# Per-batch projection hand-offs, earlier adjacency prefetch, and a reordered final-hop sum with its store on the scalar queue

A Trainium2 kernel in raw Bass, reviewed for correctness before it was run.

## The reference

~~~python
import numpy as np
import jax
import jax.numpy as jnp
def _softmax(x, axis=-1):
    return jax.nn.softmax(x, axis=axis)
def _gelu(x):
    return jax.nn.gelu(x, approximate=True)
def _silu(x):
    return jax.nn.silu(x)
def _sigmoid(x):
    return jax.nn.sigmoid(x)
def _layernorm(x, axis=-1, eps=1e-5):
    m = jnp.mean(x, axis=axis, keepdims=True)
    v = jnp.var(x, axis=axis, keepdims=True)
    return (x - m) / jnp.sqrt(v + eps)
def _scatter_add(tgt, idx, src, axis=0):
    return tgt.at[idx].add(src)
def _segment_sum(src, seg, n):
    return jax.ops.segment_sum(src, seg, n)
kernel_name = 'mk_adj_preln_d1_adj_128_31e29c'
def setup_inputs(seed: int = 0):
    np.random.seed(seed)
    _w = jnp.asarray
    def _rec_inputs():
        import jax
        import jax.numpy as jnp
        _gk = jax.random.key(seed)
        x = -0.0002928 + 1 * jax.random.normal(jax.random.fold_in(_gk, 1), (8, 2048, 128), jnp.float32)
        _a = jax.random.bernoulli(jax.random.fold_in(_gk, 2), 0.00195312, (2048, 2048))
        _a = jnp.logical_or(_a, jnp.swapaxes(_a, -1, -2))
        _a = jnp.logical_or(_a, jnp.eye(2048, dtype=bool))
        _af = _a.astype(jnp.float32)
        _af = _af * jax.random.uniform(jax.random.fold_in(_gk, 3), (2048, 2048), jnp.float32, 0.05, 0.0846872)
        adj = _af
        return x, adj
    x, adj = _rec_inputs()
    def _L0_gnn_setup():
        import jax, jax.numpy as jnp
        import numpy as np
        from jax import lax
        CONV_ORDER = 3
        def _chebyshev(adj, x, order):
            def step(carry, _):
                nxt = jnp.einsum('ij,bjc->bic', adj, carry)
                return (nxt, nxt)
            _, xs = lax.scan(step, x, None, length=order)
            return jnp.moveaxis(xs, 0, -1)
        key = jax.random.key(seed)
        k1, k2, k3, k4 = jax.random.split(key, 4)
        B, E, C_in, C_out, K, n_adjs = (8, 4096, 128, 128, CONV_ORDER, 2)
        x_1 = jax.random.normal(k1, (B, E, C_in), dtype=jnp.float32)
        adj0 = jax.random.normal(k2, (E, E), dtype=jnp.float32) / np.sqrt(E)
        adj1 = jax.random.normal(k3, (E, E), dtype=jnp.float32) / np.sqrt(E)
        kdim = K * n_adjs + 1
        std = 1.414 * np.sqrt(2.0 / float((C_in + C_out) * kdim))
        weight_1 = std * jax.random.normal(k4, (C_in, C_out, kdim), dtype=jnp.float32)
        return {'x_1': x_1, 'adj0': adj0, 'adj1': adj1, 'weight_1': weight_1}
    _L0_gnn_all = _L0_gnn_setup()
    _L0_gnn_in = {k: v for k, v in _L0_gnn_all.items() if k in ('weight_1', )}
    del _L0_gnn_all
    return {
        "x": x,
        "adj": adj,
        "L0_gnn_weight_1": _L0_gnn_in["weight_1"],
    }
def reference(x, adj, L0_gnn_weight_1):
    import jax
    import jax.numpy as jnp
    def _L0_gnn_ref(x_1, adj0, adj1, weight_1):
        import jax, jax.numpy as jnp
        import numpy as np
        from jax import lax
        CONV_ORDER = 3
        def _chebyshev(adj, x, order):
            def step(carry, _):
                nxt = jnp.einsum('ij,bjc->bic', adj, carry)
                return (nxt, nxt)
            _, xs = lax.scan(step, x, None, length=order)
            return jnp.moveaxis(xs, 0, -1)
        parts = [x_1[..., None], _chebyshev(adj0, x_1, CONV_ORDER), _chebyshev(adj1, x_1, CONV_ORDER)]
        x_all = jnp.concatenate(parts, axis=3)
        y_1 = jnp.einsum('bnik,iok->bno', x_all, weight_1)
        return y_1
    h = jnp.maximum(_layernorm(x, axis=-1), 0.0)
    x = x + _L0_gnn_ref(h, adj, adj, L0_gnn_weight_1)
    return x
_drawn_inputs = setup_inputs
def setup_inputs(seed=0):
    import zlib
    import numpy as np
    out = dict(_drawn_inputs(seed))
    spreads = {}
    factors = {}
    for name, (base, spread) in spreads.items():
        noise = np.random.default_rng([zlib.crc32(name.encode()), seed]).standard_normal(out[name].shape)
        drawn = base * np.exp(spread * noise) if base else spread * noise
        out[name] = jnp.asarray(drawn.astype(out[name].dtype))
    for name, factor in factors.items():
        out[name] = (out[name] * factor).astype(out[name].dtype)
    return out
~~~

## The kernel before

This version passed the check below.

~~~python
from contextlib import ExitStack
import concourse.bass as bass
import concourse.mybir as mybir
P = 128
B, N, C = 8, 2048, 128
NB = N // P
HB = B // 2
W = HB * C
PW = W // 2
TERMS = 4
HOPS = 3
STAGES = 2 * HOPS
PAIRS = NB // 2
CH = NB * P // 2
EPS = 1e-5
F32 = mybir.dt.float32
F32R = mybir.dt.float32r
ALU = mybir.AluOpType
ACT = mybir.ActivationFunctionType
def build(nc, x, adj, weight, out):
    ctx = ExitStack()
    with ctx:
        def sb(name, shape, dt=F32):
            return ctx.enter_context(nc.sbuf_tensor(name, shape, dt))
        def pb(name, shape):
            return ctx.enter_context(nc.psum_tensor(name, shape, F32))
        def sem(name):
            return ctx.enter_context(nc.semaphore(name))
        def sems(name):
            return [sem(f"{name}{slot}") for slot in range(2)]
        spill = nc.dram_tensor("y_spill", [2 * NB, P, 3 * W], F32, kind="Internal").ap()
        u_hi = sb("u_hi", [P, 2, NB, W], F32R)
        u_lo = sb("u_lo", [P, 2, NB, W], F32R)
        a_raw = sb("a_raw", [P, 2, CH])
        a_hi = sb("a_hi", [P, 2, NB * P], F32R)
        a_lo = sb("a_lo", [P, 2, NB * P], F32R)
        y_in = sb("y_in", [P, 2, W])
        x_res = sb("x_res", [P, 2, W])
        u_sum = sb("u_sum", [P, W])
        x_in = sb("x_in", [P, 2, W])
        x_norm = sb("x_norm", [P, 2, W])
        ht_hi = sb("ht_hi", [P, 2, PW], F32R)
        ht_lo = sb("ht_lo", [P, 2, PW], F32R)
        y_out = sb("y_out", [P, 2, 3 * W])
        v_hi = sb("v_hi", [P, TERMS * C], F32R)
        v_lo = sb("v_lo", [P, TERMS * C], F32R)
        ident = sb("ident", [P, P])
        bn = sb("bn", [P, HB, 6])
        mean_var = sb("mean_var", [P, HB, 2])
        std = sb("std", [P, HB])
        rstd = sb("rstd", [P, HB])
        eps = sb("eps", [P, 1])
        eps_std = sb("eps_std", [P, 1])
        w_raw = y_out[:, 0, :]
        ps_hop = [pb(f"ps_hop{s}", [P, W]) for s in range(2)]
        ps_turn = [pb(f"ps_turn{s}", [P, 512]) for s in range(2)]
        ps_proj = [pb(f"ps_proj{s}", [P, 2, TERMS * C]) for s in range(2)]
        w_landed = sem("w_landed")
        w_summed = sem("w_summed")
        v_hi_ready = sem("v_hi_ready")
        v_ready = sem("v_ready")
        ident_zero = sem("ident_zero")
        ident_ready = sem("ident_ready")
        eps_ready = sem("eps_ready")
        x_landed = sems("x_landed")
        bn_ready = sem("bn_ready")
        stats_ready = sem("stats_ready")
        std_ready = sem("std_ready")
        rstd_ready = sem("rstd_ready")
        norm_ready = sems("norm_ready")
        centred = sem("centred")
        norm2_ready = sems("norm2_ready")
        turned = sems("turned")
        ht_hi_ready = sems("ht_hi_ready")
        ht_ready = sems("ht_ready")
        projected = sems("projected")
        proj_hi_ready = sems("proj_hi_ready")
        proj_ready = sems("proj_ready")
        spilled = sems("spilled")
        a_landed = sems("a_landed")
        a_hi_ready = sems("a_hi_ready")
        a_ready = sems("a_ready")
        hop_done = sems("hop_done")
        y_landed = sems("y_landed")
        res_landed = sems("res_landed")
        summed = sems("summed")
        u_hi_ready = sem("u_hi_ready")
        u_ready = sem("u_ready")
        out_ready = sems("out_ready")
        stored = sem("stored")
        def final(s):
            return s % HOPS == HOPS - 1
        def inner_before(s):
            return NB * (s - s // HOPS)
        def ds(start, size):
            return bass.ds(start, size)
        def rows(tensor, copy, ib):
            return tensor[:, copy, ds(ib, 1), :].rearrange("p a w -> p (a w)")
        def pair_rows(tensor, copy, ib, w):
            return tensor[:, copy, ds(ib, 1), w * PW:(w + 1) * PW].rearrange("p a (b c) -> p (a b) c", b=2)
        def pair_terms(v, w):
            return y_out[:, v, :].rearrange("p (k q b c) -> p k q b c", k=3, q=2, b=2)[:, :, w]
        block = ctx.enter_context(nc.Block())
        @block.sync
        def _(sp):
            def load_x(unit, v, turn):
                if turn is not None:
                    sp.wait_ge(norm_ready[v], turn)
                    sp.wait_ge(norm2_ready[v], turn)
                sp.dma_start(x_in[:, v, :], x[ds(unit, 1), :, :].rearrange("a p w -> (a p) w")
                             ).then_inc(x_landed[v], 16)
            def load_a(ib, u, turn):
                for c in range(2):
                    if turn is not None:
                        sp.wait_ge(a_ready[u], 2 * turn + c + 1)
                    sp.dma_start(a_raw[:, c, :],
                                 adj[ds(ib, 1), :, c * CH:(c + 1) * CH].rearrange("a p w -> (a p) w")
                                 ).then_inc(a_landed[c], 16)
            def load_y(s, ib, u):
                k = HOPS - 1 - s % HOPS
                unit = NB * (s // HOPS) + ib
                sp.dma_start(y_in[:, u, :],
                             spill[ds(unit, 1), :, k * W:(k + 1) * W].rearrange("a p w -> (a p) w")
                             ).then_inc(y_landed[u], 16)
                if final(s):
                    sp.dma_start(x_res[:, u, :], x[ds(unit, 1), :, :].rearrange("a p w -> (a p) w")
                                 ).then_inc(res_landed[u], 16)
            load_x(0, 0, None)
            sp.dma_start(w_raw[:, 0:7 * C], weight).then_inc(w_landed, 16)
            load_x(1, 1, None)
            load_a(0, 0, None)
            with sp.Fori(0, PAIRS) as i:
                for v in range(2):
                    load_x(2 * i + 2 + v, v, i + 1)
            load_x(NB + 2, 0, PAIRS + 1)
            for s in range(STAGES):
                n0 = PAIRS * s
                proj = s == HOPS - 1
                if s % HOPS == 0:
                    for v in range(2):
                        sp.wait_ge(spilled[v], 16 * PAIRS * (s // HOPS + 1))
                if s == 0:
                    load_y(s, 0, 0)
                if final(s):
                    sp.wait_ge(summed[1], n0)
                def turn(i, rest):
                    n = n0 + i
                    for u in range(2):
                        if u == 0:
                            nxt = (s, 2 * i + 1)
                        elif rest:
                            nxt = (s, 2 * i + 2)
                        elif s < STAGES - 1:
                            nxt = (s + 1, 0)
                        else:
                            break
                        load_a(nxt[1], u, n)
                        if nxt[0] % HOPS == 0 and nxt[0] != s:
                            for v in range(2):
                                sp.wait_ge(spilled[v], 16 * PAIRS * (nxt[0] // HOPS + 1))
                        if final(s) and s == nxt[0]:
                            sp.wait_ge(out_ready[1 - u], PAIRS * (s // HOPS) + i + u)
                        elif not (u == 0 and isinstance(n, int) and n == 0):
                            sp.wait_ge(summed[1 - u], n + u)
                        load_y(*nxt, 1 - u)
                        if proj and (rest > 1 or (rest == 1 and u == 0)):
                            load_x(NB + 2 * i + 3 + u, 1 - u, PAIRS + i + 1 + u)
                ahead = 2 if proj else 1
                with sp.Fori(0, PAIRS - ahead) as i:
                    turn(i, ahead)
                for rest in reversed(range(ahead)):
                    turn(PAIRS - 1 - rest, rest)
        @block.gpsimd
        def _(pool):
            nc.gpsimd.memset(ident[:], 0.0).then_inc(ident_zero, 1)
            nc.gpsimd.memset(eps[:], EPS).then_inc(eps_ready, 1)
            pool.wait_ge(ident_zero, 1)
            nc.gpsimd.affine_select(out=ident[:], in_=ident[:], compare_op=ALU.not_equal, fill=1.0,
                                    base=0, pattern=[[-1, P]], channel_multiplier=1
                                    ).then_inc(ident_ready, 1)
            def store_y(unit, v):
                for w in range(2):
                    pool.wait_ge(proj_hi_ready[w], unit + 1)
                pool.dma_start(spill[ds(unit, 1), :, :].rearrange("a p w -> (a p) w"),
                               y_out[:, v, :]).then_inc(spilled[v], 16)
            def store_out(unit, u, m):
                pool.wait_ge(out_ready[u], m + 1)
                pool.dma_start(out[ds(unit, 1), :, :].rearrange("a p w -> (a p) w"),
                               u_sum[:]).then_inc(stored, 16)
            def normalise(unit, v, turn):
                cols = slice(PW, 2 * PW)
                by_batch = "p (b c) -> p b c"
                x_batches = x_in[:, v, cols].rearrange(by_batch, b=2)
                norm_batches = x_norm[:, v, cols].rearrange(by_batch, b=2)
                if not (isinstance(turn, int) and turn == 0):
                    pool.wait_ge(turned[1], unit - 1)
                pool.wait_ge(rstd_ready, unit + 1)
                nc.gpsimd.tensor_tensor(norm_batches, x_batches,
                                        mean_var[:, 2:4, 0:1].to_broadcast([P, 2, C]),
                                        ALU.subtract).then_inc(centred, 1)
                pool.wait_ge(centred, unit + 1)
                nc.gpsimd.tensor_tensor(norm_batches, norm_batches,
                                        rstd[:, 2:4].rearrange("p (b a) -> p b a", a=1).to_broadcast([P, 2, C]),
                                        ALU.mult).then_inc(norm2_ready[v], 1)
            def first_split_lo():
                for c in range(2):
                    cols = slice(c * CH, (c + 1) * CH)
                    pool.wait_ge(a_hi_ready[0], c + 1)
                    nc.gpsimd.tensor_tensor(a_lo[:, 0, cols], a_raw[:, c, :],
                                            a_hi[:, 0, cols].bitcast(F32), ALU.subtract
                                            ).then_inc(a_ready[0], 1)
            def project_turn(i):
                for v in range(2):
                    normalise(2 * i + v + 2, v, i + 1)
                    store_y(2 * i + v, v)
            normalise(0, 0, 0)
            normalise(1, 1, 0)
            with pool.Fori(0, PAIRS // 2) as i:
                project_turn(i)
            first_split_lo()
            with pool.Fori(PAIRS // 2, PAIRS) as i:
                project_turn(i)
            def last_hop_turn(i, last):
                for v in range(2):
                    if not last:
                        normalise(NB + 2 * i + v + 2, v, PAIRS + i + 1)
                    store_out(2 * i + v, v, i)
                    store_y(NB + 2 * i + v, v)
            with pool.Fori(0, PAIRS - 1) as i:
                last_hop_turn(i, False)
            last_hop_turn(PAIRS - 1, True)
            with pool.Fori(0, PAIRS) as i:
                for v in range(2):
                    store_out(NB + 2 * i + v, v, PAIRS + i)
            pool.wait_ge(stored, 16 * 2 * NB)
        @block.tensor
        def _(pe):
            def turn_pair(w, unit, v, turn):
                pe.wait_ge((norm_ready, norm2_ready)[w][v], turn + 1)
                pe.wait_ge(ht_ready[w], unit)
                for b in range(2):
                    last = nc.tensor.transpose(ps_turn[w][:, b * P:(b + 1) * P],
                                               x_norm[:, v, w * PW + b * C:w * PW + (b + 1) * C], ident[:])
                last.then_inc(turned[w], 1)
            def project(w, unit):
                pe.wait_ge(ht_ready[w], unit + 1)
                pe.wait_ge(proj_ready[w], unit)
                for b in range(2):
                    cols = slice(b * P, (b + 1) * P)
                    for n, (h, v) in enumerate(((ht_hi, v_lo), (ht_hi, v_hi), (ht_lo, v_hi))):
                        last = nc.tensor.matmul(ps_proj[w][:, b, :], h[:, w, cols], v[:],
                                                start=n == 0, stop=n == 2)
                last.then_inc(projected[w], 1)
            def hop(s, u, n):
                r = s % 2
                pe.wait_ge(summed[u], n)
                for jb in range(NB):
                    if jb in (0, NB // 2):
                        pe.wait_ge(a_ready[u], 2 * n + 1 + jb // (NB // 2))
                    if jb in (0, NB - 2, NB - 1):
                        rows = NB - 2 if jb == 0 else jb + 1
                        if s % HOPS:
                            pe.wait_ge(u_ready, inner_before(s) - NB + rows)
                        else:
                            for w in range(2):
                                pe.wait_ge(proj_ready[w], NB * (s // HOPS) + rows)
                    cols = slice(jb * P, (jb + 1) * P)
                    nc.tensor.matmul(ps_hop[u][:], a_hi[:, u, cols], u_lo[:, r, jb, :],
                                     start=jb == 0, stop=False)
                    nc.tensor.matmul(ps_hop[u][:], a_hi[:, u, cols], u_hi[:, r, jb, :],
                                     start=False, stop=False)
                    last = nc.tensor.matmul(ps_hop[u][:], a_lo[:, u, cols], u_hi[:, r, jb, :],
                                            start=False, stop=jb == NB - 1)
                last.then_inc(hop_done[u], 1)
            pe.wait_ge(ident_ready, 1)
            turn_pair(0, 0, 0, 0)
            turn_pair(1, 0, 0, 0)
            pe.wait_ge(v_ready, 1)
            with pe.Fori(0, PAIRS) as i:
                for v in range(2):
                    for w in range(2):
                        turn_pair(w, 2 * i + v + 1, 1 - v, i + v)
                        project(w, 2 * i + v)
            for s in range(STAGES):
                if s != HOPS - 1:
                    with pe.Fori(0, PAIRS) as i:
                        for u in range(2):
                            hop(s, u, PAIRS * s + i)
                    continue
                def turn(i, last):
                    for u in range(2):
                        unit = NB + 2 * i + u
                        hop(s, u, PAIRS * s + i)
                        for w in range(2):
                            project(w, unit)
                        if not (last and u == 1):
                            for w in range(2):
                                turn_pair(w, unit + 1, 1 - u, PAIRS + i + u)
                with pe.Fori(0, PAIRS - 1) as i:
                    turn(i, False)
                turn(PAIRS - 1, True)
        @block.scalar
        def _(act):
            def relu_turned(w, unit):
                act.wait_ge(turned[w], unit + 1)
                act.wait_ge(projected[w], unit)
                nc.scalar.activation(ht_hi[:, w, :], ps_turn[w][:, 0:PW], ACT.Relu
                                     ).then_inc(ht_hi_ready[w], 1)
            def std_dev(unit):
                act.wait_ge(stats_ready, unit + 1)
                nc.scalar.activation(std[:], mean_var[:, :, 1], ACT.Sqrt, bias=eps[:]
                                     ).then_inc(std_ready, 1)
            def proj_hi(write, ib, w, unit, v, turn):
                act.wait_ge(projected[w], unit + 1)
                nc.scalar.activation(pair_rows(u_hi, write, ib, w), ps_proj[w][:, :, 3 * C:4 * C], ACT.Copy)
                act.wait_ge(spilled[v], 16 * turn)
                nc.scalar.activation(pair_terms(v, w), ps_proj[w][:, :, 0:3 * C].rearrange(
                    "p b (k c) -> p k b c", k=3), ACT.Copy).then_inc(proj_hi_ready[w], 1)
            def split_hi(u, n):
                act.wait_ge(hop_done[u], n)
                for c in range(2):
                    blocks = 2 * n + u + 1
                    act.wait_ge(a_landed[c], 16 * blocks)
                    nc.scalar.activation(a_hi[:, u, c * CH:(c + 1) * CH], a_raw[:, c, :], ACT.Copy
                                         ).then_inc(a_hi_ready[u], 1)
            def hop_hi(s, u, n, ib):
                act.wait_ge(summed[u], n + 1)
                nc.scalar.activation(rows(u_hi, (s + 1) % 2, ib), u_sum[:], ACT.Copy
                                     ).then_inc(u_hi_ready, 1)
            act.wait_ge(eps_ready, 1)
            nc.scalar.activation(eps_std[:], eps[:], ACT.Sqrt)
            std_dev(0)
            act.wait_ge(w_summed, 1)
            nc.scalar.activation(v_hi[:], w_raw[:, 0:TERMS * C], ACT.Copy).then_inc(v_hi_ready, 1)
            std_dev(1)
            relu_turned(0, 0)
            relu_turned(1, 0)
            def project_turn(i):
                for v in range(2):
                    unit = 2 * i + v
                    std_dev(unit + 2)
                    for w in range(2):
                        relu_turned(w, unit + 1)
                        proj_hi(0, unit, w, unit, v, i)
            with act.Fori(0, PAIRS // 2) as i:
                project_turn(i)
            split_hi(0, 0)
            with act.Fori(PAIRS // 2, PAIRS) as i:
                project_turn(i)
            for s in range(STAGES):
                proj = s == HOPS - 1
                def turn(i, last):
                    n = PAIRS * s + i
                    for u in range(2):
                        ib = 2 * i + u
                        unit = NB + ib
                        end = last and u == 1
                        if proj and not last:
                            std_dev(unit + 2)
                        if not (s == STAGES - 1 and end):
                            split_hi(1 - u, n + u)
                        if not final(s):
                            hop_hi(s, u, n, ib)
                        if proj:
                            for w in range(2):
                                proj_hi((s + 1) % 2, ib, w, unit, u, PAIRS + i)
                            if not end:
                                for w in range(2):
                                    relu_turned(w, unit + 1)
                if final(s):
                    with act.Fori(0, PAIRS - 1) as i:
                        turn(i, False)
                    turn(PAIRS - 1, True)
                else:
                    with act.Fori(0, PAIRS) as i:
                        turn(i, False)
        @block.vector
        def _(dve):
            def batch_stats(unit, v, turn):
                dve.wait_ge(x_landed[v], 16 * (turn + 1))
                dve.wait_ge(stats_ready, unit)
                for b in range(HB):
                    last = nc.vector.bn_stats(bn[:, b, :], x_in[:, v, b * C:(b + 1) * C])
                last.then_inc(bn_ready, 1)
            def mean_and_var():
                for b in range(HB):
                    last = nc.vector.bn_aggr(mean_var[:, b, :], bn[:, b, :])
                last.then_inc(stats_ready, 1)
            def for_mean_and_var(unit, v, turn):
                dve.wait_ge(bn_ready, unit + 1)
                dve.wait_ge(norm_ready[1 - v], turn + v)
                dve.wait_ge(norm2_ready[1 - v], turn + v)
            def normalise(unit, v, turn):
                dve.wait_ge(std_ready, unit + 1)
                nc.vector.reciprocal(rstd[:], std[:]).then_inc(rstd_ready, 1)
                if not (isinstance(turn, int) and turn == 0):
                    dve.wait_ge(turned[0], unit - 1)
                dve.wait_ge(rstd_ready, unit + 1)
                for b in range(2):
                    cols = slice(b * C, (b + 1) * C)
                    last = nc.vector.tensor_scalar(x_norm[:, v, cols], x_in[:, v, cols],
                                                   mean_var[:, b, 0:1], rstd[:, b:b + 1],
                                                   ALU.subtract, ALU.mult)
                last.then_inc(norm_ready[v], 1)
            def turned_lo(w, unit):
                dve.wait_ge(ht_hi_ready[w], unit + 1)
                nc.vector.scalar_tensor_tensor(out=ht_lo[:, w, :], in0=ps_turn[w][:, 0:PW], scalar=0.0,
                                               in1=ht_hi[:, w, :].bitcast(F32), op0=ALU.max,
                                               op1=ALU.subtract).then_inc(ht_ready[w], 1)
            def proj_lo(write, ib, w, unit):
                dve.wait_ge(proj_hi_ready[w], unit + 1)
                nc.vector.tensor_tensor(pair_rows(u_lo, write, ib, w), ps_proj[w][:, :, 3 * C:4 * C],
                                        pair_rows(u_hi, write, ib, w).bitcast(F32), ALU.subtract
                                        ).then_inc(proj_ready[w], 1)
            def split_lo(u, n):
                for c in range(2):
                    cols = slice(c * CH, (c + 1) * CH)
                    dve.wait_ge(a_hi_ready[u], 2 * n + c + 1)
                    nc.vector.tensor_tensor(a_lo[:, u, cols], a_raw[:, c, :],
                                            a_hi[:, u, cols].bitcast(F32), ALU.subtract
                                            ).then_inc(a_ready[u], 1)
            def hop_sum(s, u, n, ib):
                dve.wait_ge(hop_done[u], n + 1)
                dve.wait_ge(y_landed[u], 16 * (n + 1))
                if final(s):
                    dve.wait_ge(stored, 16 * (NB * (s // HOPS) + ib))
                else:
                    dve.wait_ge(u_ready, inner_before(s) + ib)
                nc.vector.tensor_tensor(u_sum[:], ps_hop[u][:], y_in[:, u, :], ALU.add
                                        ).then_inc(summed[u], 1)
                if final(s):
                    m = n - PAIRS * s + PAIRS * (s // HOPS)
                    dve.wait_ge(res_landed[u], 16 * (m + 1))
                    dve.wait_ge(summed[u], n + 1)
                    nc.vector.tensor_tensor(u_sum[:], u_sum[:], x_res[:, u, :], ALU.add
                                            ).then_inc(out_ready[u], 1)
                else:
                    dve.wait_ge(u_hi_ready, inner_before(s) + ib + 1)
                    nc.vector.tensor_tensor(rows(u_lo, (s + 1) % 2, ib), u_sum[:],
                                            rows(u_hi, (s + 1) % 2, ib).bitcast(F32), ALU.subtract
                                            ).then_inc(u_ready, 1)
            batch_stats(0, 0, 0)
            dve.wait_ge(bn_ready, 1)
            mean_and_var()
            dve.wait_ge(w_landed, 16)
            nc.vector.tensor_tensor(w_raw[:, C:4 * C], w_raw[:, C:4 * C], w_raw[:, 4 * C:7 * C], ALU.add
                                    ).then_inc(w_summed, 1)
            normalise(0, 0, 0)
            dve.wait_ge(v_hi_ready, 1)
            nc.vector.tensor_tensor(v_lo[:], w_raw[:, 0:4 * C], v_hi[:].bitcast(F32), ALU.subtract
                                    ).then_inc(v_ready, 1)
            batch_stats(1, 1, 0)
            for_mean_and_var(1, 1, 0)
            mean_and_var()
            turned_lo(0, 0)
            normalise(1, 1, 0)
            batch_stats(2, 0, 1)
            for_mean_and_var(2, 0, 1)
            turned_lo(1, 0)
            mean_and_var()
            def project_turn(i):
                for v in range(2):
                    unit = 2 * i + v
                    turned_lo(0, unit + 1)
                    normalise(unit + 2, v, i + 1)
                    proj_lo(0, unit, 0, unit)
                    batch_stats(unit + 3, 1 - v, i + 1 + v)
                    for_mean_and_var(unit + 3, 1 - v, i + 1 + v)
                    turned_lo(1, unit + 1)
                    mean_and_var()
                    proj_lo(0, unit, 1, unit)
            with dve.Fori(0, PAIRS) as i:
                project_turn(i)
            for s in range(STAGES):
                proj = s == HOPS - 1
                if final(s):
                    dve.wait_ge(u_ready, inner_before(s))
                if s == HOPS:
                    dve.wait_ge(stored, 16 * NB)
                def turn(i, rest):
                    n = PAIRS * s + i
                    for u in range(2):
                        ib = 2 * i + u
                        unit = NB + ib
                        end = rest == 0 and u == 1
                        stats = proj and (rest > 1 or (rest == 1 and u == 0))
                        if proj and rest:
                            normalise(unit + 2, u, PAIRS + i + 1)
                        if stats:
                            batch_stats(unit + 3, 1 - u, PAIRS + i + 1 + u)
                            for_mean_and_var(unit + 3, 1 - u, PAIRS + i + 1 + u)
                        if not (s == STAGES - 1 and end):
                            split_lo(1 - u, n + u)
                        if stats:
                            mean_and_var()
                        hop_sum(s, u, n, ib)
                        if proj:
                            for w in range(2):
                                proj_lo((s + 1) % 2, ib, w, unit)
                            if not end:
                                for w in range(2):
                                    turned_lo(w, unit + 1)
                ahead = 2 if proj else 1 if final(s) else 0
                with dve.Fori(0, PAIRS - ahead) as i:
                    turn(i, max(ahead, 1))
                for rest in reversed(range(ahead)):
                    turn(PAIRS - 1 - rest, rest)
def kernel(x, adj, L0_gnn_weight_1):
    import numpy as np
    import concourse.bacc as bacc
    from concourse.bass_utils import run_bass_kernel_spmd
    x_units = np.ascontiguousarray(
        x.reshape(2, HB, NB, P, C).transpose(0, 2, 3, 1, 4)).reshape(2 * NB, P, W)
    panels = np.ascontiguousarray(
        adj.reshape(NB, P, NB, P).transpose(0, 3, 2, 1)).reshape(NB, P, NB * P)
    weight = np.ascontiguousarray(L0_gnn_weight_1.transpose(0, 2, 1)).reshape(C, 7 * C)
    nc = bacc.Bacc("TRN2", target_bir_lowering=False, num_devices=1)
    arrays = {"x_units": x_units, "panels": panels, "weight": weight}
    args = [nc.dram_tensor(name, a.shape, F32, kind="ExternalInput").ap() for name, a in arrays.items()]
    out = nc.dram_tensor("out", (2 * NB, P, W), F32, kind="ExternalOutput").ap()
    build(nc, *args, out)
    got = run_bass_kernel_spmd(nc, [arrays], core_ids=[0]).results[0]["out"]
    return got.reshape(2, NB, P, HB, C).transpose(0, 3, 1, 2, 4).reshape(B, N, C)
~~~

## The change

The change shortens the waits between engines in the projection and hop stages. Projection results are handed over one PSUM bank at a time through one semaphore per batch. Each adjacency panel is requested one block earlier, as soon as the staging buffer is free. In the final hops the residual is added to the spilled term while the matmuls still run, so one add remains after the hop, and the scalar queue stores the result.

~~~diff
--- before.py
+++ after.py
@@ -72,11 +72,11 @@
         norm2_ready = sems("norm2_ready")
         turned = sems("turned")
         ht_hi_ready = sems("ht_hi_ready")
         ht_ready = sems("ht_ready")
-        projected = sems("projected")
-        proj_hi_ready = sems("proj_hi_ready")
-        proj_ready = sems("proj_ready")
+        projected = [sem(f"projected{b}") for b in range(HB)]
+        proj_hi_ready = [sem(f"proj_hi_ready{b}") for b in range(HB)]
+        proj_ready = [sem(f"proj_ready{b}") for b in range(HB)]
         spilled = sems("spilled")
         a_landed = sems("a_landed")
         a_hi_ready = sems("a_hi_ready")
         a_ready = sems("a_ready")
@@ -85,22 +85,27 @@
         res_landed = sems("res_landed")
         summed = sems("summed")
         u_hi_ready = sem("u_hi_ready")
         u_ready = sem("u_ready")
+        y_added = sems("y_added")
         out_ready = sems("out_ready")
         stored = sem("stored")
         def final(s):
             return s % HOPS == HOPS - 1
         def inner_before(s):
             return NB * (s - s // HOPS)
+        def sums(s, i):
+            if final(s):
+                return PAIRS * (s - s // HOPS), PAIRS * (s // HOPS) + i
+            return PAIRS * (s - s // HOPS) + i, PAIRS * (s // HOPS)
         def ds(start, size):
             return bass.ds(start, size)
         def rows(tensor, copy, ib):
             return tensor[:, copy, ds(ib, 1), :].rearrange("p a w -> p (a w)")
-        def pair_rows(tensor, copy, ib, w):
-            return tensor[:, copy, ds(ib, 1), w * PW:(w + 1) * PW].rearrange("p a (b c) -> p (a b) c", b=2)
-        def pair_terms(v, w):
-            return y_out[:, v, :].rearrange("p (k q b c) -> p k q b c", k=3, q=2, b=2)[:, :, w]
+        def batch_rows(tensor, copy, ib, b):
+            return tensor[:, copy, ds(ib, 1), b * C:(b + 1) * C].rearrange("p a c -> p (a c)")
+        def batch_terms(v, b):
+            return y_out[:, v, :].rearrange("p (k b c) -> p k b c", k=3, b=HB)[:, :, b]
         block = ctx.enter_context(nc.Block())
         @block.sync
         def _(sp):
             def load_x(unit, v, turn):
@@ -132,38 +137,41 @@
             with sp.Fori(0, PAIRS) as i:
                 for v in range(2):
                     load_x(2 * i + 2 + v, v, i + 1)
             load_x(NB + 2, 0, PAIRS + 1)
+            load_a(1, 0, 0)
             for s in range(STAGES):
                 n0 = PAIRS * s
                 proj = s == HOPS - 1
                 if s % HOPS == 0:
                     for v in range(2):
                         sp.wait_ge(spilled[v], 16 * PAIRS * (s // HOPS + 1))
                 if s == 0:
                     load_y(s, 0, 0)
-                if final(s):
-                    sp.wait_ge(summed[1], n0)
+                if s:
+                    sp.wait_ge(summed[1], sums(s, 0)[0])
+                    sp.wait_ge(out_ready[1], sums(s, 0)[1])
                 def turn(i, rest):
                     n = n0 + i
                     for u in range(2):
-                        if u == 0:
-                            nxt = (s, 2 * i + 1)
-                        elif rest:
-                            nxt = (s, 2 * i + 2)
+                        if u == 0 or rest:
+                            nxt = (s, 2 * i + 1 + u)
                         elif s < STAGES - 1:
                             nxt = (s + 1, 0)
                         else:
                             break
-                        load_a(nxt[1], u, n)
                         if nxt[0] % HOPS == 0 and nxt[0] != s:
                             for v in range(2):
                                 sp.wait_ge(spilled[v], 16 * PAIRS * (nxt[0] // HOPS + 1))
-                        if final(s) and s == nxt[0]:
-                            sp.wait_ge(out_ready[1 - u], PAIRS * (s // HOPS) + i + u)
-                        elif not (u == 0 and isinstance(n, int) and n == 0):
-                            sp.wait_ge(summed[1 - u], n + u)
+                        if final(s):
+                            sp.wait_ge(out_ready[1 - u], sums(s, i)[1] + u)
+                        else:
+                            sp.wait_ge(summed[1 - u], sums(s, i)[0] + u)
                         load_y(*nxt, 1 - u)
+                        if rest:
+                            load_a(2 * i + 2 + u, 1 - u, n + u)
+                        elif s < STAGES - 1:
+                            load_a(u, 1 - u, n + u)
                         if proj and (rest > 1 or (rest == 1 and u == 0)):
                             load_x(NB + 2 * i + 3 + u, 1 - u, PAIRS + i + 1 + u)
                 ahead = 2 if proj else 1
                 with sp.Fori(0, PAIRS - ahead) as i:
@@ -178,16 +186,12 @@
             nc.gpsimd.affine_select(out=ident[:], in_=ident[:], compare_op=ALU.not_equal, fill=1.0,
                                     base=0, pattern=[[-1, P]], channel_multiplier=1
                                     ).then_inc(ident_ready, 1)
             def store_y(unit, v):
-                for w in range(2):
-                    pool.wait_ge(proj_hi_ready[w], unit + 1)
+                for b in range(HB):
+                    pool.wait_ge(proj_hi_ready[b], unit + 1)
                 pool.dma_start(spill[ds(unit, 1), :, :].rearrange("a p w -> (a p) w"),
                                y_out[:, v, :]).then_inc(spilled[v], 16)
-            def store_out(unit, u, m):
-                pool.wait_ge(out_ready[u], m + 1)
-                pool.dma_start(out[ds(unit, 1), :, :].rearrange("a p w -> (a p) w"),
-                               u_sum[:]).then_inc(stored, 16)
             def normalise(unit, v, turn):
                 cols = slice(PW, 2 * PW)
                 by_batch = "p (b c) -> p b c"
                 x_batches = x_in[:, v, cols].rearrange(by_batch, b=2)
@@ -223,17 +227,12 @@
             def last_hop_turn(i, last):
                 for v in range(2):
                     if not last:
                         normalise(NB + 2 * i + v + 2, v, PAIRS + i + 1)
-                    store_out(2 * i + v, v, i)
                     store_y(NB + 2 * i + v, v)
             with pool.Fori(0, PAIRS - 1) as i:
                 last_hop_turn(i, False)
             last_hop_turn(PAIRS - 1, True)
-            with pool.Fori(0, PAIRS) as i:
-                for v in range(2):
-                    store_out(NB + 2 * i + v, v, PAIRS + i)
-            pool.wait_ge(stored, 16 * 2 * NB)
         @block.tensor
         def _(pe):
             def turn_pair(w, unit, v, turn):
                 pe.wait_ge((norm_ready, norm2_ready)[w][v], turn + 1)
@@ -243,28 +242,29 @@
                                                x_norm[:, v, w * PW + b * C:w * PW + (b + 1) * C], ident[:])
                 last.then_inc(turned[w], 1)
             def project(w, unit):
                 pe.wait_ge(ht_ready[w], unit + 1)
-                pe.wait_ge(proj_ready[w], unit)
                 for b in range(2):
                     cols = slice(b * P, (b + 1) * P)
+                    pe.wait_ge(proj_ready[2 * w + b], unit)
                     for n, (h, v) in enumerate(((ht_hi, v_lo), (ht_hi, v_hi), (ht_lo, v_hi))):
                         last = nc.tensor.matmul(ps_proj[w][:, b, :], h[:, w, cols], v[:],
                                                 start=n == 0, stop=n == 2)
-                last.then_inc(projected[w], 1)
-            def hop(s, u, n):
+                    last.then_inc(projected[2 * w + b], 1)
+            def hop(s, u, i):
                 r = s % 2
-                pe.wait_ge(summed[u], n)
+                n = PAIRS * s + i
+                pe.wait_ge(summed[u], sums(s, i)[0])
+                pe.wait_ge(out_ready[u], sums(s, i)[1])
                 for jb in range(NB):
                     if jb in (0, NB // 2):
                         pe.wait_ge(a_ready[u], 2 * n + 1 + jb // (NB // 2))
                     if jb in (0, NB - 2, NB - 1):
                         rows = NB - 2 if jb == 0 else jb + 1
                         if s % HOPS:
                             pe.wait_ge(u_ready, inner_before(s) - NB + rows)
                         else:
-                            for w in range(2):
-                                pe.wait_ge(proj_ready[w], NB * (s // HOPS) + rows)
+                            pe.wait_ge(proj_ready[HB - 1], NB * (s // HOPS) + rows)
                     cols = slice(jb * P, (jb + 1) * P)
                     nc.tensor.matmul(ps_hop[u][:], a_hi[:, u, cols], u_lo[:, r, jb, :],
                                      start=jb == 0, stop=False)
                     nc.tensor.matmul(ps_hop[u][:], a_hi[:, u, cols], u_hi[:, r, jb, :],
@@ -284,14 +284,14 @@
             for s in range(STAGES):
                 if s != HOPS - 1:
                     with pe.Fori(0, PAIRS) as i:
                         for u in range(2):
-                            hop(s, u, PAIRS * s + i)
+                            hop(s, u, i)
                     continue
                 def turn(i, last):
                     for u in range(2):
                         unit = NB + 2 * i + u
-                        hop(s, u, PAIRS * s + i)
+                        hop(s, u, i)
                         for w in range(2):
                             project(w, unit)
                         if not (last and u == 1):
                             for w in range(2):
@@ -302,32 +302,39 @@
         @block.scalar
         def _(act):
             def relu_turned(w, unit):
                 act.wait_ge(turned[w], unit + 1)
-                act.wait_ge(projected[w], unit)
+                act.wait_ge(projected[2 * w + 1], unit)
                 nc.scalar.activation(ht_hi[:, w, :], ps_turn[w][:, 0:PW], ACT.Relu
                                      ).then_inc(ht_hi_ready[w], 1)
             def std_dev(unit):
                 act.wait_ge(stats_ready, unit + 1)
                 nc.scalar.activation(std[:], mean_var[:, :, 1], ACT.Sqrt, bias=eps[:]
                                      ).then_inc(std_ready, 1)
             def proj_hi(write, ib, w, unit, v, turn):
-                act.wait_ge(projected[w], unit + 1)
-                nc.scalar.activation(pair_rows(u_hi, write, ib, w), ps_proj[w][:, :, 3 * C:4 * C], ACT.Copy)
                 act.wait_ge(spilled[v], 16 * turn)
-                nc.scalar.activation(pair_terms(v, w), ps_proj[w][:, :, 0:3 * C].rearrange(
-                    "p b (k c) -> p k b c", k=3), ACT.Copy).then_inc(proj_hi_ready[w], 1)
+                for b in range(2):
+                    bank = ps_proj[w][:, b, :]
+                    act.wait_ge(projected[2 * w + b], unit + 1)
+                    nc.scalar.activation(batch_rows(u_hi, write, ib, 2 * w + b), bank[:, 3 * C:4 * C], ACT.Copy)
+                    nc.scalar.activation(batch_terms(v, 2 * w + b),
+                                         bank[:, 0:3 * C].rearrange("p (k c) -> p k c", k=3), ACT.Copy
+                                         ).then_inc(proj_hi_ready[2 * w + b], 1)
             def split_hi(u, n):
                 act.wait_ge(hop_done[u], n)
                 for c in range(2):
                     blocks = 2 * n + u + 1
                     act.wait_ge(a_landed[c], 16 * blocks)
                     nc.scalar.activation(a_hi[:, u, c * CH:(c + 1) * CH], a_raw[:, c, :], ACT.Copy
                                          ).then_inc(a_hi_ready[u], 1)
-            def hop_hi(s, u, n, ib):
-                act.wait_ge(summed[u], n + 1)
+            def hop_hi(s, u, i, ib):
+                act.wait_ge(summed[u], sums(s, i)[0] + 1)
                 nc.scalar.activation(rows(u_hi, (s + 1) % 2, ib), u_sum[:], ACT.Copy
                                      ).then_inc(u_hi_ready, 1)
+            def store_out(unit, u, m):
+                act.wait_ge(out_ready[u], m + 1)
+                act.dma_start(out[ds(unit, 1), :, :].rearrange("a p w -> (a p) w"),
+                              u_sum[:]).then_inc(stored, 16)
             act.wait_ge(eps_ready, 1)
             nc.scalar.activation(eps_std[:], eps[:], ACT.Sqrt)
             std_dev(0)
             act.wait_ge(w_summed, 1)
@@ -358,10 +365,12 @@
                         if proj and not last:
                             std_dev(unit + 2)
                         if not (s == STAGES - 1 and end):
                             split_hi(1 - u, n + u)
-                        if not final(s):
-                            hop_hi(s, u, n, ib)
+                        if final(s):
+                            store_out(NB * (s // HOPS) + ib, u, PAIRS * (s // HOPS) + i)
+                        else:
+                            hop_hi(s, u, i, ib)
                         if proj:
                             for w in range(2):
                                 proj_hi((s + 1) % 2, ib, w, unit, u, PAIRS + i)
                             if not end:
@@ -373,8 +382,9 @@
                     turn(PAIRS - 1, True)
                 else:
                     with act.Fori(0, PAIRS) as i:
                         turn(i, False)
+            act.wait_ge(stored, 16 * 2 * NB)
         @block.vector
         def _(dve):
             def batch_stats(unit, v, turn):
                 dve.wait_ge(x_landed[v], 16 * (turn + 1))
@@ -407,39 +417,43 @@
                 nc.vector.scalar_tensor_tensor(out=ht_lo[:, w, :], in0=ps_turn[w][:, 0:PW], scalar=0.0,
                                                in1=ht_hi[:, w, :].bitcast(F32), op0=ALU.max,
                                                op1=ALU.subtract).then_inc(ht_ready[w], 1)
             def proj_lo(write, ib, w, unit):
-                dve.wait_ge(proj_hi_ready[w], unit + 1)
-                nc.vector.tensor_tensor(pair_rows(u_lo, write, ib, w), ps_proj[w][:, :, 3 * C:4 * C],
-                                        pair_rows(u_hi, write, ib, w).bitcast(F32), ALU.subtract
-                                        ).then_inc(proj_ready[w], 1)
+                for b in range(2):
+                    dve.wait_ge(proj_hi_ready[2 * w + b], unit + 1)
+                    nc.vector.tensor_tensor(batch_rows(u_lo, write, ib, 2 * w + b),
+                                            ps_proj[w][:, b, 3 * C:4 * C],
+                                            batch_rows(u_hi, write, ib, 2 * w + b).bitcast(F32),
+                                            ALU.subtract).then_inc(proj_ready[2 * w + b], 1)
             def split_lo(u, n):
                 for c in range(2):
                     cols = slice(c * CH, (c + 1) * CH)
                     dve.wait_ge(a_hi_ready[u], 2 * n + c + 1)
                     nc.vector.tensor_tensor(a_lo[:, u, cols], a_raw[:, c, :],
                                             a_hi[:, u, cols].bitcast(F32), ALU.subtract
                                             ).then_inc(a_ready[u], 1)
-            def hop_sum(s, u, n, ib):
-                dve.wait_ge(hop_done[u], n + 1)
+            def hop_sum(s, u, i, ib):
+                n = PAIRS * s + i
                 dve.wait_ge(y_landed[u], 16 * (n + 1))
                 if final(s):
+                    m = sums(s, i)[1]
+                    dve.wait_ge(res_landed[u], 16 * (m + 1))
+                    nc.vector.tensor_tensor(y_in[:, u, :], y_in[:, u, :], x_res[:, u, :], ALU.add
+                                            ).then_inc(y_added[u], 1)
+                    dve.wait_ge(y_added[u], m + 1)
                     dve.wait_ge(stored, 16 * (NB * (s // HOPS) + ib))
-                else:
-                    dve.wait_ge(u_ready, inner_before(s) + ib)
+                    dve.wait_ge(hop_done[u], n + 1)
+                    nc.vector.tensor_tensor(u_sum[:], ps_hop[u][:], y_in[:, u, :], ALU.add
+                                            ).then_inc(out_ready[u], 1)
+                    return
+                dve.wait_ge(u_ready, inner_before(s) + ib)
+                dve.wait_ge(hop_done[u], n + 1)
                 nc.vector.tensor_tensor(u_sum[:], ps_hop[u][:], y_in[:, u, :], ALU.add
                                         ).then_inc(summed[u], 1)
-                if final(s):
-                    m = n - PAIRS * s + PAIRS * (s // HOPS)
-                    dve.wait_ge(res_landed[u], 16 * (m + 1))
-                    dve.wait_ge(summed[u], n + 1)
-                    nc.vector.tensor_tensor(u_sum[:], u_sum[:], x_res[:, u, :], ALU.add
-                                            ).then_inc(out_ready[u], 1)
-                else:
-                    dve.wait_ge(u_hi_ready, inner_before(s) + ib + 1)
-                    nc.vector.tensor_tensor(rows(u_lo, (s + 1) % 2, ib), u_sum[:],
-                                            rows(u_hi, (s + 1) % 2, ib).bitcast(F32), ALU.subtract
-                                            ).then_inc(u_ready, 1)
+                dve.wait_ge(u_hi_ready, inner_before(s) + ib + 1)
+                nc.vector.tensor_tensor(rows(u_lo, (s + 1) % 2, ib), u_sum[:],
+                                        rows(u_hi, (s + 1) % 2, ib).bitcast(F32), ALU.subtract
+                                        ).then_inc(u_ready, 1)
             batch_stats(0, 0, 0)
             dve.wait_ge(bn_ready, 1)
             mean_and_var()
             dve.wait_ge(w_landed, 16)
@@ -492,9 +506,9 @@
                         if not (s == STAGES - 1 and end):
                             split_lo(1 - u, n + u)
                         if stats:
                             mean_and_var()
-                        hop_sum(s, u, n, ib)
+                        hop_sum(s, u, i, ib)
                         if proj:
                             for w in range(2):
                                 proj_lo((s + 1) % 2, ib, w, unit)
                             if not end:
~~~

## The check

The check is the build for the chip, then a run in the instruction-level simulator with its race detector on. The run must end, and the outputs must be finite and agree with the reference within bounds. The ways it can end:

A. it passes
B. a data race: two accesses to the same memory (SBUF, PSUM or DRAM) that nothing orders, a PSUM bank conflict among them
C. a semaphore race: a wait that different increments can meet, or an increment or clear that is not ordered with a wait and can change what the wait sees
D. deadlock or hang: instructions wait on each other for ever, whether the build finds the cycle, the simulator stops, or the run times out
E. NaN or inf turns up in an output or on the way
F. wrong values: finite, but they differ from the reference by more than the check allows
G. a read of memory that was never written or still holds another tile's data, or an access out of bounds
H. the build refuses the kernel: no space, an operand or instruction that the hardware rules do not allow, or a check of the builder such as low-precision accumulation
I. the chip stops the program with an error

## The review, before the run

**Adjacency staging `a_raw`, `a_landed`, `a_ready`.** Panel k+1 may overwrite chunk c only after panel k is split.
- `load_a(1, 0, 0)` waits for `a_ready[0]` >= 1, 2, which the pool's `first_split_lo` supplies.
- In the turns, `load_a(2 * i + 2 + u, 1 - u, n + u)` names the preceding panel's slot and turn for both u.
- The stage hand-over `load_a(u, 1 - u, n + u)` is also right, and 96 panels are loaded in all.
- There is no data race here.

**Position of that wait in the sync stream (least trust).** `load_a` for panel 2n+2 now waits on the split of panel 2n+1, which DVE performs in the same turn. At this point in the stream the old code waited on panel 2n, split one turn earlier. In stage 2 the sync turn also feeds x to the second projection, and `load_x(NB + 2 * i + 3 + u, ...)` stands after `load_a`.

Numbers for s = 2, i = 0, u = 0, so n = 16:
- Sync issues `load_y` for block 1, then reaches `load_a(2, 1, 16)`, whose first wait is `a_ready[1] >= 33`. Stages 0 and 1 split 16 slot-1 panels, two chunks each, so the count is 32.
- The 33rd increment can come only from DVE `split_lo(1, 16)`. The pool increments only `a_ready[0]`.
- In that turn DVE runs `normalise(18, 0, 9)`, then `batch_stats(19, 1, 9)`, and only then `split_lo(1, 16)`.
- `batch_stats` waits for `x_landed[1] >= 160`, the tenth slot-1 load. Before the stages, slot 1 received units 1, 3, ..., 17: nine loads, 144. The extra `load_x(NB + 2, 0, ...)` is slot 0.
- Unit 19 is loaded by the `load_x` behind the blocked `load_a`.

Sync waits for DVE's split, and DVE waits for sync's x load. The Trainium skill's DMA page says that a DMA's semaphore wait is taken on the issuing sequencer, so the later `load_x` cannot overtake it. PE then stops in block 1 at `a_ready[1]`, and ACT stops in a later wait. Stages 0 and 1 escape because they have no `batch_stats` in their turns.

**Anything that fails earlier?**
- `ps_proj`: each b is its own 2 KiB bank. PE waits `proj_ready[2 * w + b]`, ACT waits `projected[2 * w + b]`, and DVE waits `proj_hi_ready[2 * w + b]`. Safe.
- `ht_hi`/`ht_lo`: reuse waits `projected[2 * w + 1]`, the later of PE's two in-order groups. Safe.
- Hop operands: `proj_ready[HB - 1]` is DVE's last increment for a unit, and DVE has seen all four `proj_hi_ready` by then. Safe.
- `y_out`: ACT waits `spilled[v]` before writing, and the pool waits for all four batches before storing. Moving the wait earlier closes no cycle, because store unit-2 needs only earlier work.
- `sums`: the (`summed`, `out_ready`) bases are (0,0), (8,0), (16,0), (16,8), (24,8), (32,8) for stages 0 to 5, and match the increments. Waits for zero already existed.
- `y_in`, `x_res`: the in-place add is ordered by `y_landed`, `res_landed` and `y_added`. Reloads wait `out_ready`. Safe.
- `u_sum`: inner hops wait `u_ready`, final hops wait `stored`, and stage 3 waits `stored >= 16 * NB`. Only one store is in flight. Safe.
- The stage 2 to 3 `spilled` wait needs nothing still unissued by sync, so it adds no second cycle.
- Views: `batch_rows` gives [P, 128]; `batch_terms` and the bank view both give [P, 3, 128]. Eight PSUM banks are used, and the eight extra semaphores stay below the 256 on the core, of which some are reserved.
- Numerics: the final sum is only reassociated in fp32.

Moving `load_x` ahead of `load_a` in the stage-2 turn would remove the cycle.

Chances: A 3%, B 1%, C 1%, D 93%, E 0.3%, F 0.5%, G 0.2%, H 0.8%, I 0.2%.

Forecast: D.

## The result

The version deadlocked.

~~~text
DeadlockException: Deadlock detected!
simulate(): machine quiescent with 5 timeline(s) still parked — deadlock:
  core 0 I-1266: parked on SemWait { wait: SyncWait { sync_type: semaphore, id: 143, ant_name: Some("a_ready1"), wait_mode: sem_ge_reg, wait_value: None, wait_reg: Some("PE_tmp_1172") }, receive_overhead_ns: 12 }
  core 0 I-2985: parked on SemWait { wait: SyncWait { sync_type: semaphore, id: 108, ant_name: Some("x_landed1"), wait_mode: sem_ge_reg, wait_value: None, wait_reg: Some("DVE_tmp_2982") }, receive_overhead_ns: 11 }
  core 0 I-3548: parked on SemWait { wait: SyncWait { sync_type: semaphore, id: 143, ant_name: Some("a_ready1"), wait_mode: sem_ge_reg, wait_value: None, wait_reg: Some("SP_tmp_283") }, receive_overhead_ns: 0 }
  core 0 I-3636: parked on SemWait { wait: SyncWait { sync_type: semaphore, id: 156, ant_name: Some("out_ready0"), wait_mode: sem_ge_reg, wait_value: None, wait_reg: Some("Activation_tmp_2258") }, receive_overhead_ns: 4 }
  core 0 I-793: parked on SemWait { wait: SyncWait { sync_type: semaphore, id: 128, ant_name: Some("proj_hi_ready0"), wait_mode: sem_ge_reg, wait_value: None, wait_reg: Some("Pool_tmp_782") }, receive_overhead_ns: 8 }
  Core 0: DVE waits for SP, SP waits for DVE.
  The program has branches, so an instruction said to be still to come may never run.
  Core 0: DVE is stuck at I-2985 (EventSemaphore, just before kernel.py:393): x_landed1 (Sem108) is 144 and must be >= 160. SP I-311 (DMACopy, kernel.py:115) would add 16, but comes 8 instructions after I-3548, where SP is stuck; 1 more instruction would add to it.
  Core 0: SP is stuck at I-3548 (FusedRegOps, just before kernel.py:121): a_ready1 (Sem143) is 32 and must be >= 33. DVE I-3002 (TensorTensor, kernel.py:431) would add 1, but comes 8 instructions after I-2985, where DVE is stuck; 13 more instructions would add to it.
  Core 0: PE is stuck at I-1266 (EventSemaphore, just before kernel.py:268): a_ready1 (Sem143) is 32 and must be >= 33. DVE I-3002 (TensorTensor, kernel.py:431) would add 1, but comes 8 instructions after I-2985, where DVE is stuck; 13 more instructions would add to it.
  Core 0: PL is stuck at I-793 (EventSemaphore, just before kernel.py:192): proj_hi_ready0 (Sem128) is 16 and must be >= 17. ACT I-2283 (Activation, kernel.py:319) would add 1, but comes 6 instructions after I-3636, where ACT is stuck; 3 more instructions would add to it.
[cut]
~~~

## The repair

A later version passed the same check. Against the failing version:

~~~diff
--- before.py
+++ after.py
@@ -153,6 +153,8 @@
                 def turn(i, rest):
                     n = n0 + i
                     for u in range(2):
+                        if proj and (rest > 1 or (rest == 1 and u == 0)):
+                            load_x(NB + 2 * i + 3 + u, 1 - u, PAIRS + i + 1 + u)
                         if u == 0 or rest:
                             nxt = (s, 2 * i + 1 + u)
                         elif s < STAGES - 1:
@@ -171,8 +173,6 @@
                             load_a(2 * i + 2 + u, 1 - u, n + u)
                         elif s < STAGES - 1:
                             load_a(u, 1 - u, n + u)
-                        if proj and (rest > 1 or (rest == 1 and u == 0)):
-                            load_x(NB + 2 * i + 3 + u, 1 - u, PAIRS + i + 1 + u)
                 ahead = 2 if proj else 1
                 with sp.Fori(0, PAIRS - ahead) as i:
                     turn(i, ahead)
~~~

## Which parts matter

Each of these was run through the same check:

- only the part of the repair at lines 156 to 156 (from `if u == 0 or rest:`) of the failing version: failed with a data race ("RaceCondition: Single-core race (core 0) / READ(x_in) without proper synchronization with prior op WRITE(x_in) that updates x_landed1 to 176, but this READ only waited on x_landed1 >= 160. The prior op is SDMA packets on HWDGE queue of SP (qSPDynamicHW) engines 0,1,2,3,4,5,6,7,8,9,10,11,12,13,14,15 (#127 on engine 0). / Prior Instruction I-314 :  SP DMACopy wait:S[norm2_ready1]>=R[SP_tmp_264] out=[dt.float32@x_in_set+512:[[1024, 128], [1, 512]], R64[SP_bcreg0_lo:SP_bcreg0_hi]] in=[dt.float32@x_units_set:R[SP_tmp_274][[512, 128], [1, 512]], R64[SP_bcreg0_")
- only the part of the repair at lines 174 to 175 (from `if proj and (rest > 1 or (rest == 1 and u == 0)):`) of the failing version: deadlocked, as before

## Why

**The fault.** In the sync turn of stage 2, `load_a(2 * i + 2 + u, 1 - u, n + u)` stands before `load_x(NB + 2 * i + 3 + u, 1 - u, PAIRS + i + 1 + u)`. In the DVE turn, `batch_stats(unit + 3, 1 - u, PAIRS + i + 1 + u)` stands before `split_lo(1 - u, n + u)`. The first line of each stream waits for the second line of the other.

**The arithmetic at s = 2, i = 0, u = 0 (n = 16).**
- Sync issues `load_y` for block 1, then calls `load_a(2, 1, 16)`. With c = 0 its wait is `a_ready[1] >= 2 * 16 + 0 + 1`, which is 33.
- Stages 0 and 1 split sixteen slot-1 panels in two chunks each, so `a_ready[1]` is 32. The 33rd increment is the first chunk of `split_lo(1, 16)`.
- Ahead of that split, DVE runs `batch_stats(19, 1, 9)`, which waits for `x_landed[1] >= 16 * 10`, or 160.
- Slot 1 has received units 1, 3, ..., 17, which is nine loads, or 144. Unit 19 comes from the `load_x` behind the blocked `load_a`.

The tool prints the same numbers. DVE has `x_landed1` at 144 and needs 160, and SP's DMACopy stands 8 instructions after the place where SP is stuck. SP has `a_ready1` at 32 and needs 33, and DVE's TensorTensor stands 8 instructions after the place where DVE is stuck.

**The other three engines are bystanders.**
- PE waits in `hop(2, 1, 0)` for the same 33.
- ACT waits for `out_ready0`, which DVE gives in `hop_sum`, after `split_lo`.
- The pool waits in `store_y(16, 0)` for `proj_hi_ready0` to reach 17, and ACT would supply it after the store where it is stuck.

**Why the earlier version ran.** Its `load_a(nxt[1], u, n)` waited at this point for `a_ready[0]` at 33 and 34. DVE's `split_lo(0, 16)` in the last half turn of stage 1 supplies those, with no new x load needed. The change asks for each panel one half turn sooner in the sync stream, so the wait at this point now falls on a split that stands behind `batch_stats`. The `load_x` call itself was not altered.

**The repair.** It puts the same `load_x`, with the same condition and arguments, at the head of the half turn. Its own waits, `norm_ready[1]` and `norm2_ready[1]` at 9, are met by the normalise of unit 17. DVE and the pool do that before their stage-2 turns, so the load goes out, DVE passes `batch_stats`, splits, and sync's `load_a` follows. This cures the order: each x unit is still loaded once and no wait is weakened.

**Both halves are needed.**
- With only the insertion, each of these units is loaded twice. The tool names a write that takes `x_landed1` to 176, which is the eleventh slot-1 load: nine, the new call, and the old call in the same half turn. That old call stands after `load_a(2, 1, 16)`, so sync had got past the deadlock point. The duplicate's waits are already met, so it rewrites `x_in` under a reader that waited only for 160.
- With only the removal, the sync program never loads unit 19 or those after it. That run deadlocked as before.

No line of the repair is unrelated.

**Not settled.** The printed part of the message for the insertion run does not say which engine's read of `x_in` was caught. Other possible cures, such as moving the split ahead of the statistics on DVE, were not run.

## On a chip

The fault would hang a chip too: each stream stops at a wait that only a later instruction of the other can satisfy. This rests on the code and on the Trainium skill's "Debugging Trainium Hangs", which lists unsatisfiable semaphore waits as a cause of kernel hangs; no chip run is shown.

## The review in hindsight

The review was right in letter, place and numbers. The deciding step was to treat the wait inside `load_a` by its position in the sync stream, apart from whether it protects `a_raw`. The buffer check alone had closed safely: "There is no data race here."

It then followed the one possible source of the 33rd increment into DVE's stage-2 turn, found `batch_stats(19, 1, 9)` ahead of it, and counted nine slot-1 x loads against the ten needed. The tool later printed the same 32 against 33 and 144 against 160.

Its closing suggestion, to move `load_x` ahead of `load_a`, is what the passing version does. It named where PE stops, left ACT's wait unnamed and did not place the pool; neither affects the forecast. No real flaw shows in the part that decided the case.

## What to carry to other kernels

When a prefetch is moved earlier in its stream, its buffer-reuse wait moves with it, ahead of work in that stream that used to come first. Check what else the consumer needs before the event that the wait names, and whether the same issuing stream supplies it further down. Count this with real semaphore values in each stage that adds work to the shared loop, since here stages 0 and 1 have no `batch_stats` and only stage 2 closed the cycle. When such a load is relocated, remove the old call as well: leaving both turned the deadlock into a data race.
